# Tile 0 activation quantisation split between the Vector and Scalar engines, with the matching semaphore counts and the Scalar engine's opening order

A Trainium2 kernel in raw Bass, reviewed for correctness before it was run.

## The reference

~~~python
import numpy as np
import jax
import jax.numpy as jnp
def _softmax(x, axis=-1):
    return jax.nn.softmax(x, axis=axis)
def _gelu(x):
    return jax.nn.gelu(x, approximate=True)
def _silu(x):
    return jax.nn.silu(x)
def _sigmoid(x):
    return jax.nn.sigmoid(x)
def _layernorm(x, axis=-1, eps=1e-05):
    m = jnp.mean(x, axis=axis, keepdims=True)
    v = jnp.var(x, axis=axis, keepdims=True)
    return (x - m) / jnp.sqrt(v + eps)
def _scatter_add(tgt, idx, src, axis=0):
    return tgt.at[idx].add(src)
def _segment_sum(src, seg, n):
    return jax.ops.segment_sum(src, seg, n)
kernel_name = 'mk_flamingo_gated_d1_seqx_r2_026acd'
def setup_inputs(seed: int=0):
    np.random.seed(seed)
    _w = jnp.asarray
    def _rec_inputs():
        import jax
        import jax.numpy as jnp
        _rk = jax.random.key(seed)
        x = -0.000125 + 0.9999 * jax.random.normal(jax.random.fold_in(_rk, 1), (2, 1024, 2048), jnp.float32)
        _lenS = 1024 - jax.random.randint(jax.random.fold_in(_rk, 7), (2,), 0, max(1, 1024 // 4) + 1, jnp.int32)
        _lenS2 = 2048 - jax.random.randint(jax.random.fold_in(_rk, 8), (2,), 0, max(1, 2048 // 4) + 1, jnp.int32)
        _ctx_4096P = jax.random.normal(jax.random.fold_in(_rk, 11), (2, 16, 2048), jnp.float32)
        _ctx_4096c = jax.random.dirichlet(jax.random.fold_in(_rk, 511), 0.3 * jnp.ones((16,), jnp.float32), (2, 2048))
        _ctx_4096t = jnp.einsum('bsk,bkd->bsd', _ctx_4096c, _ctx_4096P)
        _ctx_4096t = _ctx_4096t * jax.lax.rsqrt(jnp.mean(jnp.square(_ctx_4096t)) + 1e-12) * 0.953939
        ctx_4096 = -5.72187e-05 + 0.999849 * (_ctx_4096t + 0.3 * jax.random.normal(jax.random.fold_in(_rk, 611), (2, 2048, 2048), jnp.float32))
        _g = jax.random.normal(jax.random.fold_in(_rk, 9001), (2, 1), jnp.float32)
        _g = jnp.sign(_g) * jnp.maximum(jnp.abs(_g), 1.0) + (_g == 0) * 1.0
        g_xattn = _g[0]
        g_ffn = _g[1]
        return (x, ctx_4096, g_xattn, g_ffn)
    x, ctx_4096, g_xattn, g_ffn = _rec_inputs()
    def _L0_xattn_setup():
        import jax, jax.numpy as jnp
        import numpy as np
        QMIN = 0.0
        QMAX = 255.0
        def fake_quant(x, scale, zp):
            s = scale.reshape(())
            z = zp.reshape(())
            q = jnp.clip(jnp.round(x / s + z), QMIN, QMAX)
            return (q - z) * s
        key = jax.random.key(seed)
        k1, k2 = jax.random.split(key)
        B, M, K, N = (4, 1024, 2048, 2048)
        x1 = jax.random.normal(k1, (B, M, K), dtype=jnp.float32)
        x2 = jax.random.normal(k2, (B, K, N), dtype=jnp.float32)
        x1_scale = jnp.full((1,), 8.0 / 255.0, dtype=jnp.float32)
        x1_zp = jnp.full((1,), 128.0, dtype=jnp.float32)
        x2_scale = jnp.full((1,), 8.0 / 255.0, dtype=jnp.float32)
        x2_zp = jnp.full((1,), 128.0, dtype=jnp.float32)
        return {'x1': x1, 'x2': x2, 'x1_scale': x1_scale, 'x1_zp': x1_zp, 'x2_scale': x2_scale, 'x2_zp': x2_zp}
    _L0_xattn_all = _L0_xattn_setup()
    _L0_xattn_in = {k: v for k, v in _L0_xattn_all.items() if k in ('x1_scale', 'x1_zp', 'x2_scale', 'x2_zp')}
    del _L0_xattn_all
    def _L0_ffn_setup():
        import jax, jax.numpy as jnp
        import numpy as np
        OUT, IN, RANK = (2048, 2048, 512)
        B, T = (4, 2048)
        key = jax.random.key(seed)
        kx, ku, ks, kv = jax.random.split(key, 4)
        x = jax.random.normal(kx, (B, T, IN), dtype=jnp.float32)
        U = jax.random.normal(ku, (OUT, RANK), dtype=jnp.float32) / np.sqrt(OUT)
        S = jax.random.uniform(ks, (RANK,), dtype=jnp.float32, minval=0.1, maxval=10.0)
        S = jnp.sort(S)[::-1]
        V = jax.random.normal(kv, (IN, RANK), dtype=jnp.float32) / np.sqrt(IN)
        return {'x': x, 'U': U, 'S': S, 'V': V}
    _L0_ffn_all = _L0_ffn_setup()
    _L0_ffn_in = {k: v for k, v in _L0_ffn_all.items() if k in ('U', 'S', 'V')}
    del _L0_ffn_all
    return {'x': x, 'ctx_4096': ctx_4096, 'g_xattn': g_xattn, 'g_ffn': g_ffn, 'L0_xattn_x1_scale': _L0_xattn_in['x1_scale'], 'L0_xattn_x1_zp': _L0_xattn_in['x1_zp'], 'L0_xattn_x2_scale': _L0_xattn_in['x2_scale'], 'L0_xattn_x2_zp': _L0_xattn_in['x2_zp'], 'L0_ffn_U': _L0_ffn_in['U'], 'L0_ffn_S': _L0_ffn_in['S'], 'L0_ffn_V': _L0_ffn_in['V']}
def reference(x, ctx_4096, g_xattn, g_ffn, L0_xattn_x1_scale, L0_xattn_x1_zp, L0_xattn_x2_scale, L0_xattn_x2_zp, L0_ffn_U, L0_ffn_S, L0_ffn_V):
    import jax
    import jax.numpy as jnp
    def _L0_xattn_ref(x1, x2, x1_scale, x1_zp, x2_scale, x2_zp):
        import jax, jax.numpy as jnp
        import numpy as np
        QMIN = 0.0
        QMAX = 255.0
        def fake_quant(x, scale, zp):
            s = scale.reshape(())
            z = zp.reshape(())
            q = jnp.clip(jnp.round(x / s + z), QMIN, QMAX)
            return (q - z) * s
        q1 = fake_quant(x1, x1_scale, x1_zp)
        q2 = fake_quant(x2, x2_scale, x2_zp)
        return jnp.matmul(q1, q2)
    def _L0_ffn_ref(x, U, S, V):
        import jax, jax.numpy as jnp
        import numpy as np
        OUT, IN, RANK = (2048, 2048, 512)
        B, T = (4, 2048)
        weight = U * S[None, :] @ V.T
        return jnp.einsum('bti,oi->bto', x, weight)
    x = x + jnp.tanh(g_xattn[0]) * _L0_xattn_ref(_layernorm(x, axis=-1), ctx_4096, L0_xattn_x1_scale, L0_xattn_x1_zp, L0_xattn_x2_scale, L0_xattn_x2_zp)
    x = x + jnp.tanh(g_ffn[0]) * _L0_ffn_ref(_layernorm(x, axis=-1), L0_ffn_U, L0_ffn_S, L0_ffn_V)
    return x
_drawn_inputs = setup_inputs
def setup_inputs(seed=0):
    import zlib
    import numpy as np
    out = dict(_drawn_inputs(seed))
    spreads = {}
    factors = {}
    for name, (base, spread) in spreads.items():
        noise = np.random.default_rng([zlib.crc32(name.encode()), seed]).standard_normal(out[name].shape)
        drawn = base * np.exp(spread * noise) if base else spread * noise
        out[name] = jnp.asarray(drawn.astype(out[name].dtype))
    for name, factor in factors.items():
        out[name] = (out[name] * factor).astype(out[name].dtype)
    return out
~~~

## The kernel before

This version passed the check below.

Parts that the change does not touch are left out, as marked.

~~~python
import concourse.bass as bass
from concourse import mybir
from contextlib import ExitStack
def gated_block_program(nc, x, ctx_in, params, U_t, S, V, out):
    f32, bf16, f16 = mybir.dt.float32, mybir.dt.bfloat16, mybir.dt.float16
    i32, u8 = mybir.dt.int32, mybir.dt.uint8
    ALU, ACT, AX = mybir.AluOpType, mybir.ActivationFunctionType, mybir.AxisListType
    P = 128
    NB, SEQ, D = x.shape
    RANK = V.shape[1]
    KT = D // P
    RT = RANK // P
    W = 512
    HW = 1024
    NQ = D // W
    TB = SEQ // P
    NT = NB * TB
    CK = 2
    CQ = KT // CK
    CB = NQ * CQ
    R = 4
    G = 3
    NST = 10
    CG = 4
    GW = P // CG
    H_PE = (5, 6, 7)
    X_PE = TB - 1
    NU8 = 8
    EPS = 1e-5
    MAGIC = 1.5 * 2.0 ** 23
    XS = 2.0 ** 9
    WS = 2.0 ** 14
    HS = 2.0 ** -15
# ... lines 34 to 39 left out
    with es:
        def sb(name, shape, dt):
            return es.enter_context(nc.sbuf_tensor(name, shape, dt))
        def sem(name):
            return es.enter_context(nc.semaphore(name))
        q2 = sb("q2", [P, NQ, KT, W], bf16)
        v_hl = sb("v_hl", [P, KT, 2, W], f16)
        u_hl = sb("u_hl", [P, NQ, RT, 2, W], f16)
        ring = sb("ring", [P, R, D], f32)
        corr = sb("corr", [P, D], f32)
        qn = sb("qn", [P, D], bf16)
        qT = sb("qT", [P, 2, KT, P], bf16)
        xn = sb("xn", [P, HW], f32)
        xs = sb("xs", [P, 2, 2, HW], f16)
        xT = sb("xT", [P, 2, 2, KT // 2, P], f16)
        hbuf = sb("hbuf", [P, 2, 2 * RT, P], f16)
# ... lines 56 to 63 left out
        st2 = sb("st2", [P, R, NQ, 6], f32)
        ln1 = sb("ln1", [P, 2, 10], f32)
        ln2 = sb("ln2", [P, 2, 10], f32)
        r1p = sb("r1p", [P, R, NQ], f32)
# ... lines 68 to 72 left out
        bank = [es.enter_context(nc.psum_tensor(f"bank{i}", [P, W], f32)) for i in range(8)]
        hs, hT = hbuf[:, 0, :, :], hbuf[:, 1, :, :]
        x_u8 = qn[:, HW:D].bitcast(u8)
        s_all = corr[:, 3 * W:3 * W + RANK]
        v_raw = u_hl[:, :, :, :, :].rearrange("p n r a w -> p (n r) (a w)").bitcast(f32)
        junk = hT.rearrange("p k w -> p (k w)").bitcast(bf16)
        flat2 = lambda a: a.rearrange("p a w -> p (a w)")
        v_room = v_hl[:, :, :, :].rearrange("p k a w -> p k (a w)").bitcast(f32)
        q2_room = q2[:, :, :, :].rearrange("p n k w -> p n (k w)").bitcast(f32)\
            .rearrange("p n (s a w) -> p n s a w", s=4, a=CK)
        stages = [v_room[:, CK * i:CK * i + CK, :] for i in range(8)] + [stage[:, i, :, :] for i in range(2)]
        xT_q = lambda g: xT[:, g, :, :, :].rearrange("p a k w -> p (a k) w").bitcast(bf16)
        q_in = {0: qT[:, 1, :, :], 1: xT_q(0), 2: xT_q(1)}
        qT_of = lambda t: q_in[t] if t < G else qT[:, (t + 1) % 2, :, :]
        hT_of = lambda u: hT if u < NT - 1 else qT[:, 1, 0:2 * RT, :].bitcast(f16)
        u_homes = [(qn[:, :].bitcast(f32), flat2(qT[:, 1, :, :]).bitcast(f32)),
                   (flat2(v_raw[:, 3 * NQ:3 * NQ + 2, :]), flat2(v_raw[:, 3 * NQ + 2:KT, :])),
                   (flat2(stage[:, 0, :, :]), flat2(stage[:, 1, :, :])),
                   (flat2(u8r[:, 0:4, :]).bitcast(f32), flat2(u8r[:, 4:8, :]).bitcast(f32))]
        u_half = lambda n, i: u_homes[n][i]
        u_raw = lambda n, r: u_homes[n][r // 2][:, r % 2 * W:(r % 2 + 1) * W]
        (C_R1, C_R2, C_C1, C_C2, C_NC1, C_NC2, _, C_F2, C_TG1, C_TG2, C_AF1, C_AF2, C_A, C_AFF,
         C_SMAX, C_SMIN, C_TV, C_EPS, C_WARM) = [const[:, i:i + 1] for i in range(19)]
        C_R, C_C, C_NC, C_F, C_TG, C_AF = [const[:, i:i + 2] for i in range(0, 12, 2)]
        P_S1, P_S2, P_Z1, P_Z2 = [par[:, i:i + 1] for i in range(4)]
        P_S, P_Z, P_G, s_col = par[:, 0:2], par[:, 2:4], par[:, 4:6], par[:, 6:6 + RT]
        par_in = sem("par_in")
        x_in = [[sem(f"x_in{i}_{n}") for n in range(NQ)] for i in range(R)]
        s_in = sem("s_in")
        stage_in = [sem(f"stage_in{i}") for i in range(NST)]
        room_in = [sem(f"room_in{i}") for i in range(4)]
        spare_in = {k: sem(f"spare_in_{k}") for k in ("xn", "qn", "corr0", "corr1")}
        v_in = [sem(f"v_in{i}") for i in range(CQ)]
        u_in = [sem(f"u_in{n}") for n in range(NQ)]
        qT_in = sem("qT_in")
        xT_in = [sem(f"xT_in{g}") for g in range(2)]
        hT_in = sem("hT_in")
        hT_written = sem("hT_written")
        hT_copied = sem("hT_copied")
        xT_written = sem("xT_written")
        xT_copied = sem("xT_copied")
        ident_free = sem("ident_free")
        y_stored = [[sem(f"y_stored{i}_{n}") for n in range(NQ)] for i in range(R)]
        setup_ready = sem("setup_ready")
        ident_ready = sem("ident_ready")
        tanh_ready = sem("tanh_ready")
        small = sem("small")
        ratio_ready = sem("ratio_ready")
        centre_ready = sem("centre_ready")
        const_ready = sem("const_ready")
        smax_ready = sem("smax_ready")
        ctx_u8 = sem("ctx_u8")
        ctx_u8_dve = sem("ctx_u8_dve")
        ctx_u8_pool = sem("ctx_u8_pool")
        q2_pool = sem("q2_pool")
        q2_dve = sem("q2_dve")
        colsum_done = sem("colsum_done")
        parts_ready = sem("parts_ready")
        colsum_summed = sem("colsum_summed")
        corr_ready = sem("corr_ready")
        st_done = sem("st_done")
        var1_ready = sem("var1_ready")
        root1_ready = sem("root1_ready")
        var2_ready = sem("var2_ready")
        root2_ready = sem("root2_ready")
        ln2_ready = sem("ln2_ready")
        q_u8 = sem("q_u8")
        qn_ready = sem("qn_ready")
        row_ready = sem("row_ready")
        t_written = sem("t_written")
        t_read = sem("t_read")
        x1_row = sem("x1_row")
        x1_pre = sem("x1_pre")
        s1_done = sem("s1_done")
        x1_ready = sem("x1_ready")
        st2_ready = sem("st2_ready")
        xn_ready = sem("xn_ready")
        xs_hi = sem("xs_hi")
        xs_lo = sem("xs_lo")
        mm3_half = sem("mm3_half")
        mm3_done = sem("mm3_done")
        h_hi = sem("h_hi")
        h_lo = sem("h_lo")
        y_done = sem("y_done")
        y_ready = sem("y_ready")
        sq_done = sem("sq_done")
        norm_sum = sem("norm_sum")
        norm_total = sem("norm_total")
        norm_root = sem("norm_root")
        norm_ready = sem("norm_ready")
        split_hi = sem("split_hi")
        split_lo = sem("split_lo")
        xt = lambda t: ring[:, t % R, :]
        xq = lambda t, n: ring[:, t % R, n * W:(n + 1) * W]
        MIXED = [(6, 0), (6, 1), (7, 0), (6, 2), (6, 3), (7, 1), (7, 2), (7, 3)]
        unit = lambda t, n: G * n + t if t < G else 6 * NQ + MIXED.index((t, n)) if t in (6, 7) else NQ * t + n
        part_count = lambda t, h=1: 2 * t + h + 1 if t < G else 2 * G + t - G + 1
        WHOLE = (27, 31)
        POOL_WHOLE = (1, 2, 3, 4, 5)
        on_dve = lambda c: c in WHOLE or CQ <= c < CB and c % 2 == 1
        act_u8 = lambda c: c + 1 - sum(i <= c for i in WHOLE + POOL_WHOLE)
        dve_count = lambda c: sum(on_dve(i) for i in range(c + 1))
        pool_count = lambda c: c + 1 - dve_count(c)
        unit_bank = lambda t, n: bank[4 * (n % 2) + t] if t < G else bank[(unit(t, n) - NQ * G) % 3]
        colsum_bank = lambda b, n: bank[4 * (n % 2) + 3] if b == 0 else bank[n]
        h_bank = lambda u: bank[3 + u % 2]
        x_dma = lambda u: u + 1 - (u > X_PE)
        x_bank = lambda g, half: bank[(2 * g + half) % 3]
        h_dma = lambda u: u + 1 - sum(v <= u for v in H_PE)
        ident_h = ident_b[:, :].bitcast(f16)
        y_bank = lambda i: bank[5 + i % 3]
        chunk = lambda c: (c // CB, c % CB // CQ, c % CQ)
        q2_chunk = lambda c: flat2(q2[:, c % CB // CQ, CK * (c % CQ):CK * (c % CQ) + CK, :])
        KORD = [[12, 13, 14, 15, 8, 9, 10, 11], [0, 1, 2, 3, 4, 5, 6, 7]]
        VORD = [k // 2 for g in KORD for k in g[::2]]
        VP = KT // 2
        GROUPS = ((0, 1), (1, NQ + 1))
        xhalf = lambda t, g: ring[:, t % R, (1 - g) * HW:(2 - g) * HW]
        S1_END = lambda t: unit(t, NQ - 1) + 1
        stage0, stage1 = stages[8:10]
        room = [q2_room[:, 3, i, :, :] for i in range(4)]
        SPOT, used = {}, {}
        for c in range(CB):
            SPOT[c] = (stages[c % NST], stage_in[c % NST], c - NST)
        pair = lambda a: a.rearrange("p (a w) -> p a w", a=CK)
        PLACES = {"stage0": (stage0, stage_in[8]), "stage1": (stage1, stage_in[9]),
                  "xn": (pair(xn[:, :]), spare_in["xn"]), "qn": (pair(qn[:, :].bitcast(f32)), spare_in["qn"]),
                  "corr0": (pair(corr[:, 0:HW]), spare_in["corr0"]), "corr1": (pair(corr[:, HW:D]), spare_in["corr1"])}
        for i in range(4):
            PLACES[f"room{i}"] = (room[i], room_in[i])
        ORDER = ["stage0", "stage1"] * 5 + ["xn", "qn", "corr0", "corr1", "stage0", "stage1", "qn", "corr0", "corr1",
                                            "stage0", "stage1", "room0", "room1", "room2", "room3", "corr0", "corr1",
                                            "stage0", "stage1", "corr0", "corr1", "stage0"]
        for i, spot in enumerate(ORDER):
            SPOT[CB + i] = PLACES[spot] + (used.get(spot),)
            used[spot] = CB + i
        XN_CHUNK = CB + ORDER.index("xn")
        QN_CHUNK, CORR_CHUNK = used["qn"], max(used["corr0"], used["corr1"])
        LANDED = {c: 16 * sum(SPOT[i][1] is SPOT[c][1] for i in range(c + 1)) for c in range(2 * CB)}
        NEXT = {SPOT[c][2]: c for c in range(CB, 2 * CB) if SPOT[c][2] is not None}
        block = es.enter_context(nc.Block())
        @block.gpsimd
        def _(pool):
            def op2(c):
                b, n, i = chunk(c)
                if c in POOL_WHOLE:
                    pool.wait_ge(SPOT[c][1], LANDED[c])
                    nc.gpsimd.tensor_scalar(u8r[:, c % NU8, :], flat2(SPOT[c][0]), C_R2, P_Z2, ALU.mult, ALU.add)\
                        .then_inc(ctx_u8_pool, 1)
                    pool.wait_ge(ctx_u8_pool, POOL_WHOLE.index(c) + 1)
                else:
                    pool.wait_ge(ctx_u8, act_u8(c))
                if c == 0:
                    pool.wait_ge(centre_ready, 1)
                if b > 0:
                    pool.wait_ge(s1_done, unit(TB * b - 1, n) + 1)
                nc.gpsimd.tensor_scalar(q2_chunk(c), u8r[:, c % NU8, :], C_NC2, 1.0, ALU.add, ALU.mult)\
                    .then_inc(q2_pool, 1)
            def pre_row(t):
                pool.wait_ge(q_u8, part_count(t))
                pool.wait_ge(row_ready, t + 1)
                nc.gpsimd.tensor_scalar(xt(t), xt(t), bvec[:, t % R, 1:2], 1.0, ALU.add, ALU.mult).then_inc(x1_row, 1)
            def pre(t, n):
                pool.wait_ge(x1_row, t + 1)
                pool.wait_ge(corr_ready, NQ * (t // TB) + n + 1)
                nc.gpsimd.tensor_tensor(xq(t, n), xq(t, n), corr[:, n * W:(n + 1) * W], ALU.add).then_inc(x1_pre, 1)
            nc.gpsimd.memset(ident_b[:, :], 0.0).then_inc(setup_ready, 1)
            nc.gpsimd.memset(ones_f[:, :], 1.0).then_inc(setup_ready, 1)
            nc.gpsimd.memset(ones_b[:, :], 1.0).then_inc(setup_ready, 1)
            nc.gpsimd.memset(C_EPS, EPS).then_inc(setup_ready, 1)
            pool.wait_ge(setup_ready, 4)
            nc.gpsimd.affine_select(out=ident_b[:, :], in_=ident_b[:, :], compare_op=ALU.not_equal, fill=1.0,
                                    base=0, pattern=[[-1, P]], channel_multiplier=1).then_inc(ident_ready, 1)
            for c in range(CQ):
                if not on_dve(c):
                    op2(c)
            for n in range(NQ - 1):
                for i, c in enumerate(range(CQ * (n + 1), CQ * (n + 2), 2)):
                    op2(c)
                    if n == 0 and i < G:
                        pre_row(i)
                for t in range(G):
                    pre(t, n)
            for t in range(G):
                pre(t, NQ - 1)
            for t in range(G, NT):
                if t == TB:
                    for c in range(CB, 2 * CB):
                        op2(c)
                if t == G:
                    pool.wait_ge(t_written, 2 * G)
                    nc.gpsimd.memset(ident_h, 0.0).then_inc(ident_free, 1)
                    pool.wait_ge(ident_free, 1)
                    nc.gpsimd.affine_select(out=ident_h, in_=ident_h, compare_op=ALU.not_equal, fill=1.0, base=0,
                                            pattern=[[-1, P]], channel_multiplier=1).then_inc(ident_ready, 1)
                if t not in (6, 7):
                    pre_row(t)
                    for n in range(NQ):
                        pre(t, n)
                elif t == 6:
                    for v, n in MIXED:
                        if n == 0:
                            pre_row(v)
                        pre(v, n)
        @block.sync
        def _(sp):
# ... lines 279 to 293 left out
            def q_transpose(t):
                sp.wait_ge(qn_ready, part_count(t))
                if t > G:
                    sp.wait_ge(s1_done, S1_END(t - 2 if t > G + 1 else 0))
# ... lines 298 to 438 left out
        def _(pe):
            def q_pieces(t, h):
                if t == 2:
                    pe.wait_ge(t_read, h + 1)
                pe.wait_ge(qn_ready, part_count(t, h))
                dst = bank[4 + 2 * (t % 2) + h][:, :].bitcast(bf16)
                for k in range(8):
# ... lines 446 to 651 left out
            mm3(7)
            mm4(6)
            h_pieces(7)
            for n in range(NQ - 1):
                colsum(1, n)
            mm4(7)
            colsum(1, NQ - 1)
            s1_part(8, 0)
            colsum_total(NQ - 1)
            for n in range(1, NQ):
                s1_part(8, n)
            s1(9)
            mm3(8)
            s1(10)
            for u in range(TB, NT - 1):
                mm3(u + 1)
                mm4(u)
                if u + 3 < NT:
                    s1(u + 3)
            mm4(NT - 1)
        @block.scalar
        def _(act):
            def op1(c):
                act.wait_ge(SPOT[c][1], LANDED[c])
                if c >= NU8 and c < CB or c >= CB + NU8:
                    if on_dve(c - NU8):
                        act.wait_ge(q2_dve, dve_count(c - NU8))
                    else:
                        act.wait_ge(q2_pool, pool_count(c - NU8))
                nc.scalar.activation(u8r[:, c % NU8, :], flat2(SPOT[c][0]), ACT.Identity,
                                     bias=P_Z2, scale=C_R2).then_inc(ctx_u8, 1)
            def refill(c):
                b, n, i = chunk(c)
                if SPOT[c][2] is not None:
                    act.wait_ge(ctx_u8, act_u8(SPOT[c][2]))
                act.dma_start(SPOT[c][0], ctx_k[b, :, CK * i:CK * i + CK, n * W:(n + 1) * W]).then_inc(SPOT[c][1], 16)
            def stream(a, b):
                for i in range(a, b):
                    op1(CB + i)
                    if CB + i in NEXT:
                        refill(NEXT[CB + i])
            def op2(t):
                if t < G:
                    for h in range(2):
                        act.wait_ge(q_u8, part_count(t, h))
                        if h == 1:
                            act.wait_ge(qn_ready, part_count(t, 0))
                        nc.scalar.activation(qn[:, h * HW:(h + 1) * HW], x_u8[:, h * HW:(h + 1) * HW], ACT.Identity,
                                             bias=C_NC1, accum_out=r1p[:, t % R, h:h + 1]).then_inc(qn_ready, 1)
                else:
                    act.wait_ge(q_u8, part_count(t))
                    if t >= R:
                        act.wait_ge(row_ready, t - R + 1)
                    nc.scalar.activation(qn[:, :], x_u8, ACT.Identity, bias=C_NC1,
                                         accum_out=r1p[:, t % R, 0:1]).then_inc(qn_ready, 1)
            def qT_half(t, h):
                act.wait_ge(t_written, 2 * t + h + 1)
                nc.scalar.activation(qT_of(t)[:, 8 * h:8 * h + 8, :].rearrange("p k w -> p (k w)"),
                                     bank[4 + 2 * (t % 2) + h][:, :].bitcast(bf16), ACT.Copy).then_inc(t_read, 1)
            def root1(t):
                act.wait_ge(var1_ready, t + 1)
                nc.scalar.activation(ln1[:, t % 2, 3:4], ln1[:, t % 2, 1:2], ACT.Sqrt, bias=C_EPS).then_inc(root1_ready, 1)
            def root2(u):
                act.wait_ge(var2_ready, u + 1)
                nc.scalar.activation(ln2[:, u % 2, 3:4], ln2[:, u % 2, 1:2], ACT.Sqrt, bias=C_EPS).then_inc(root2_ready, 1)
            def weight_root(g):
                w0, w1 = GROUPS[g]
                act.wait_ge(norm_total, g + 1)
                nc.scalar.activation(wsc[:, 1, w0:w1], wsc[:, 0, w0:w1], ACT.Sqrt).then_inc(norm_root, 1)
            def x_hi_half(u, g):
                scale, bias = ln2[:, u % 2, 8:9], ln2[:, u % 2, 9:10]
                act.wait_ge(ln2_ready, u + 1)
                if u - 1 == X_PE:
                    act.wait_ge(xT_written, 2 * g + 2)
                elif u > 0:
                    act.wait_ge(xT_in[g], 16 * x_dma(u - 1))
                nc.scalar.activation(xs[:, g, 0, :], xhalf(u, g), ACT.Identity, bias=bias, scale=scale).then_inc(xs_hi, 1)
            def x_hi(u):
                x_hi_half(u, 0)
                x_hi_half(u, 1)
            def hid_hi(u):
                act.wait_ge(mm3_half, 2 * u + 2)
                if u - 1 in H_PE:
                    act.wait_ge(hT_written, H_PE.index(u - 1) + 1)
                elif u > 0:
                    act.wait_ge(hT_in, 16 * h_dma(u - 1))
                else:
                    act.wait_ge(s1_done, S1_END(G - 1))
                nc.scalar.activation(hs[:, 0:RT, :].rearrange("p k w -> p (k w)"), h_bank(u)[:, :], ACT.Copy, scale=HS)\
                    .then_inc(h_hi, 1)
            def hT_copy(u):
                act.wait_ge(hT_written, H_PE.index(u) + 1)
                act.wait_ge(y_done, NQ * u)
                nc.scalar.activation(hT[:, :, :].rearrange("p k w -> p (k w)"), h_bank(u)[:, :].bitcast(f16), ACT.Copy)\
                    .then_inc(hT_copied, 1)
            def column_parts(n):
                act.wait_ge(colsum_done, NQ + n + 1)
                act.wait_ge(x1_pre, unit(TB - 1, n) + 1)
                if n == 0:
                    act.wait_ge(ctx_u8, act_u8(CORR_CHUNK))
                nc.scalar.activation(corr[:, n * W:(n + 1) * W], colsum_bank(1, n)[:, :], ACT.Copy,
                                     scale=1.0 / GW).then_inc(parts_ready, 1)
            def column_correction(b, n):
                if b > 0:
                    act.wait_ge(colsum_summed, n + 1)
                else:
                    act.wait_ge(colsum_done, n + 1)
                    if n == 0:
                        act.wait_ge(const_ready, 1)
                    elif n == NQ - 1:
                        act.wait_ge(smax_ready, 1)
                nc.scalar.activation(corr[:, n * W:(n + 1) * W], colsum_bank(b, n)[:, :], ACT.Identity,
                                     bias=C_AFF, scale=C_AF1).then_inc(corr_ready, 1)
            squares = [0]
            def square(i, src):
                if squares[0]:
                    act.wait_ge(sq_done, squares[0])
                squares[0] += 1
                nc.scalar.activation(junk, src, ACT.Square, accum_out=ssq[:, i:i + 1]).then_inc(sq_done, 1)
            def v_square(j):
                act.wait_ge(v_in[j], 16)
                square(j, v_raw[:, 2 * j:2 * j + 2, :].rearrange("p k w -> p (k w)"))
            def u_squares(n):
                act.wait_ge(u_in[n], 32)
                for i in range(2):
                    square(8 + 2 * n + i, u_half(n, i))
            def v_high(i):
                act.wait_ge(norm_ready, 1)
                k = slice(2 * VORD[i], 2 * VORD[i] + 2)
                if i == 0:
                    act.wait_ge(ctx_u8, act_u8(CB - 1))
                    act.wait_ge(ctx_u8_dve, len(WHOLE))
                    act.wait_ge(ctx_u8_pool, len(POOL_WHOLE))
                nc.scalar.activation(v_hl[:, k, 0, :], v_raw[:, k, :], ACT.Copy, scale=wsc[:, 3, 0:1])\
                    .then_inc(split_hi, 1)
            def u_high(n):
                act.wait_ge(norm_ready, 2)
                act.wait_ge(split_lo, VP + RT * (0, 0, 0, 2)[n])
                for r in range(RT):
                    nc.scalar.activation(u_hl[:, n, r, 0, :], u_raw(n, r), ACT.Copy, scale=us_scale[:, n, r:r + 1])\
                        .then_inc(split_hi, 1)
            for n in (0, 1):
                act.dma_start(xq(0, n), x_rows[0:P, n * W:(n + 1) * W]).then_inc(x_in[0][n], 16)
            act.wait_ge(par_in, 16)
            nc.scalar.activation(C_TG, P_G, ACT.Tanh).then_inc(tanh_ready, 1)
            act.wait_ge(setup_ready, 4)
            nc.scalar.activation(C_WARM, C_EPS, ACT.Sqrt)
            root1(0)
            op1(0)
            act.wait_ge(centre_ready, 1)
            op2(0)
            qT_half(0, 0)
            root1(1)
            qT_half(0, 1)
            op2(1)
            qT_half(1, 0)
            root1(2)
            qT_half(1, 1)
            op1(6)
            op1(7)
            op2(2)
            qT_half(2, 0)
            op1(8)
            qT_half(2, 1)
            for c in range(9, 14):
                op1(c)
            column_correction(0, 0)
            for c in range(14, 20):
                op1(c)
            for c in range(20, 24):
                op1(c)
            column_correction(0, 1)
            op1(24)
            root1(3)
            op1(25)
            v_square(VORD[0])
            op1(26)
            op2(3)
            op1(28)
            column_correction(0, 2)
            v_square(VORD[1])
            op1(29)
            op1(30)
            for j in VORD[2:6]:
                v_square(j)
            column_correction(0, 3)
            for j in VORD[6:8]:
                v_square(j)
            root2(0)
            weight_root(0)
            x_hi(0)
            for i in range(VP):
                v_high(i)
# ... lines 845 to 941 left out
        def _(dve):
            ts, stt, tt = nc.vector.tensor_scalar, nc.vector.scalar_tensor_tensor, nc.vector.tensor_tensor
            smalls = [0]
            def step(ins):
                smalls[0] += 1
                ins.then_inc(small, 1)
                dve.wait_ge(small, smalls[0])
            def early(ins):
                smalls[0] += 1
                ins.then_inc(small, 1)
            def ratios():
                dve.wait_ge(par_in, 16)
                nc.vector.reciprocal(C_R, P_S).then_inc(ratio_ready, 1)
                dve.wait_ge(ratio_ready, 1)
                step(ts(C_C, P_Z, 0.0, 255.0, ALU.max, ALU.min))
                step(ts(C_C, C_C, MAGIC, None, ALU.add))
                step(ts(C_C, C_C, MAGIC, None, ALU.subtract))
                ts(C_NC, C_C, -1.0, None, ALU.mult).then_inc(centre_ready, 1)
                dve.wait_ge(centre_ready, 1)
            def constants():
                step(tt(C_F, P_Z, C_C, ALU.subtract))
                dve.wait_ge(tanh_ready, 1)
                step(ts(C_A, C_TG1, P_S1, P_S2, ALU.mult, ALU.mult))
                step(ts(C_AF, C_F, C_A, -1.0, ALU.mult, ALU.mult))
                ts(C_AFF, C_AF1, -float(D), C_F2, ALU.mult, ALU.mult).then_inc(const_ready, 1)
                dve.wait_ge(const_ready, 1)
            def largest_s():
                dve.wait_ge(s_in, 16)
                step(nc.vector.tensor_reduce(C_SMAX, s_all, AX.X, ALU.max))
                step(nc.vector.tensor_reduce(C_SMIN, s_all, AX.X, ALU.min))
                ts(C_SMAX, C_SMIN, -1.0, C_SMAX, ALU.mult, ALU.max).then_inc(smax_ready, 1)
                dve.wait_ge(smax_ready, 1)
            def sums1(t):
                for n in range(NQ):
                    dve.wait_ge(x_in[t % R][n], 16 * (t // R + 1))
                    ins = nc.vector.bn_stats(st1[:, n, :], xq(t, n))
                ins.then_inc(st_done, 1)
            def variance1(t):
                mean, var, neg, _, half_var = [ln1[:, t % 2, i:i + 1] for i in range(5)]
                dve.wait_ge(st_done, t + 1)
                nc.vector.bn_aggr(ln1[:, t % 2, 0:2], st1[:, :, :]).then_inc(var1_ready, 1)
                dve.wait_ge(var1_ready, t + 1)
                early(ts(neg, mean, -1.0, None, ALU.mult))
                early(ts(half_var, var, EPS, -0.5, ALU.add, ALU.mult))
            def quantise(t):
                neg, root, half_var, y, ratio, a, scale, bias = [ln1[:, t % 2, i:i + 1] for i in range(2, 10)]
                dve.wait_ge(root1_ready, t + 1)
                step(nc.vector.reciprocal(y, root))
                early(ts(ratio, y, C_R1, None, ALU.mult))
                step(ts(a, half_var, y, y, ALU.mult, ALU.mult))
                step(ts(scale, a, 1.5, ratio, ALU.add, ALU.mult))
                step(ts(bias, neg, scale, P_Z1, ALU.mult, ALU.add))
                if 0 < t <= G:
                    dve.wait_ge(t_written, 2 * t)
                elif t > G:
                    dve.wait_ge(qT_in, 16 * (t - G))
                if t == R:
                    dve.wait_ge(split_lo, VP + RT)
                if t == TB:
                    dve.wait_ge(ctx_u8, act_u8(QN_CHUNK))
                if t < G:
                    for h in range(2):
                        ts(x_u8[:, h * HW:(h + 1) * HW], ring[:, t % R, h * HW:(h + 1) * HW], scale, bias,
                           ALU.mult, ALU.add).then_inc(q_u8, 1)
                else:
                    ts(x_u8, xt(t), scale, bias, ALU.mult, ALU.add).then_inc(q_u8, 1)
            def row_correction(t):
                dve.wait_ge(qn_ready, part_count(t))
                if t >= R:
                    dve.wait_ge(x1_row, t - R + 1)
                if t < G:
                    ins = ts(bvec[:, t % R, 1:2], r1p[:, t % R, 0:1], r1p[:, t % R, 1:2], C_AF2, ALU.add, ALU.mult)
                else:
                    ins = ts(bvec[:, t % R, 1:2], r1p[:, t % R, 0:1], C_AF2, None, ALU.mult)
                ins.then_inc(row_ready, 1)
            def op2(c):
                if c in WHOLE:
                    dve.wait_ge(SPOT[c][1], LANDED[c])
                    if c >= NU8:
                        dve.wait_ge(q2_dve, dve_count(c - NU8))
                    ts(u8r[:, c % NU8, :], flat2(SPOT[c][0]), C_R2, P_Z2, ALU.mult, ALU.add).then_inc(ctx_u8_dve, 1)
                    dve.wait_ge(ctx_u8_dve, WHOLE.index(c) + 1)
                else:
                    dve.wait_ge(ctx_u8, act_u8(c))
                ts(q2_chunk(c), u8r[:, c % NU8, :], C_NC2, None, ALU.add).then_inc(q2_dve, 1)
            def x1_unit(t, n):
                i = unit(t, n)
                dve.wait_ge(x1_pre, i + 1)
                dve.wait_ge(s1_done, i + 1)
                stt(xq(t, n), unit_bank(t, n)[:, :], C_A, xq(t, n), ALU.mult, ALU.add).then_inc(x1_ready, 1)
                dve.wait_ge(x1_ready, i + 1)
                nc.vector.bn_stats(st2[:, t % R, n, :], xq(t, n)).then_inc(st2_ready, 1)
            def x1_units(t, ns):
                for n in ns:
                    x1_unit(t, n)
            def variance2(u):
                mean, var, neg, _, half_var = [ln2[:, u % 2, i:i + 1] for i in range(5)]
                dve.wait_ge(st2_ready, S1_END(u))
                if u >= 2:
                    dve.wait_ge(xs_hi, 2 * (u - 1))
                nc.vector.bn_aggr(ln2[:, u % 2, 0:2], st2[:, u % R, :, :]).then_inc(var2_ready, 1)
                dve.wait_ge(var2_ready, u + 1)
                early(ts(neg, mean, -1.0, None, ALU.mult))
                early(ts(half_var, var, EPS, -0.5, ALU.add, ALU.mult))
            def scale2(u):
                neg, root, half_var, y, scaled, a, scale, bias = [ln2[:, u % 2, i:i + 1] for i in range(2, 10)]
                dve.wait_ge(root2_ready, u + 1)
                step(nc.vector.reciprocal(y, root))
                early(ts(scaled, y, XS, None, ALU.mult))
                step(ts(a, half_var, y, y, ALU.mult, ALU.mult))
                step(ts(scale, a, 1.5, scaled, ALU.add, ALU.mult))
                ts(bias, neg, scale, None, ALU.mult).then_inc(ln2_ready, 1)
            def stats2(u):
                variance2(u)
                scale2(u)
            def x_lo_half(u, g):
                mean, scale = ln2[:, u % 2, 0:1], ln2[:, u % 2, 8:9]
                if 2 * u + g > 0:
                    dve.wait_ge(xs_lo, 2 * u + g)
                if u == 6 and g == 0:
                    dve.wait_ge(ctx_u8, act_u8(XN_CHUNK))
                ts(xn[:, :], xhalf(u, g), mean, scale, ALU.subtract, ALU.mult).then_inc(xn_ready, 1)
                dve.wait_ge(xn_ready, 2 * u + g + 1)
                dve.wait_ge(xs_hi, 2 * u + g + 1)
# ... lines 1066 to 1075 left out
            def hid_lo(u):
                dve.wait_ge(h_hi, u + 1)
                flat = lambda a: a.rearrange("p k w -> p (k w)")
                stt(flat(hs[:, RT:2 * RT, :]), h_bank(u)[:, :], HS, flat(hs[:, 0:RT, :]), ALU.mult, ALU.subtract)\
                    .then_inc(h_lo, 1)
            def y_unit(u, n):
                i = NQ * u + n
                dve.wait_ge(y_done, i + 1)
                stt(xq(u, n), y_bank(i)[:, :], cy[:, n:n + 1], xq(u, n), ALU.mult, ALU.add).then_inc(y_ready, 1)
            def y_units(u):
                for n in range(NQ):
                    y_unit(u, n)
            def norm_sum_up(g):
# ... lines 1089 to 1092 left out
                else:
                    sums = bank[7][:, 8:16].rearrange("p (n a) -> p n a", a=2)
                nc.vector.tensor_reduce(wsc[:, 0, w0:w1], sums, AX.X, ALU.add).then_inc(norm_total, 1)
            def norm(g):
                w0, w1 = GROUPS[g]
                root, power, scale = [wsc[:, i, w0:w1] for i in range(1, 4)]
                dve.wait_ge(norm_root, g + 1)
                step(ts(root, root, C_SMAX if g else 1.0, 1e-30, ALU.mult, ALU.max))
                step(ts(power.bitcast(i32), root.bitcast(i32), 0x7F800000, None, ALU.bitwise_and))
                step(nc.vector.reciprocal(scale, power))
                step(ts(scale, scale, WS, None, ALU.mult))
                if g == 0:
                    step(ts(C_TV, power, 1.0 / (XS * HS * WS * WS), None, ALU.mult))
                    ts(C_TV, C_TV, C_TG2, None, ALU.mult).then_inc(norm_ready, 1)
                else:
                    step(ts(cy[:, :], power, C_TV, None, ALU.mult))
                    for n in range(NQ):
                        ins = ts(us_scale[:, n, :], s_col, wsc[:, 3, 1 + n:2 + n], None, ALU.mult)
# ... lines 1111 to 1303 left out
_SCALARS = ['L0_xattn_x1_scale', 'L0_xattn_x2_scale', 'L0_xattn_x1_zp', 'L0_xattn_x2_zp', 'g_xattn', 'g_ffn']
_OUTS = [((2, 1024, 2048), 'float32')]
def kernel(**inputs):
# ... lines 1307 to 1312 left out
    S = _np.asarray(inputs['L0_ffn_S'])
# ... lines 1314 to 1316 left out
    for name, a in (('x', inputs['x']), ('ctx_4096', inputs['ctx_4096']), ('params', params),
# ... lines 1318 to 1320 left out
        args.append(nc.dram_tensor(f"in_{name}_dram", a.shape, _mybir.dt.from_np(a.dtype), kind="ExternalInput").ap())
    for i, (shape, dtype) in enumerate(_OUTS):
        dt = _mybir.dt.from_np(_np.dtype(dtype))
        args.append(nc.dram_tensor(f"out_{i}_dram", shape, dt, kind="ExternalOutput").ap())
# ... lines 1325 to 1328 left out
~~~

## The change

The first row tile's quantisation is on the critical path at start-up, so its two column halves are now produced in parallel. The Vector engine keeps the first half. The Scalar engine computes the second as one Identity activation, using the per-row scale and bias that the Vector engine publishes through `quant_ready`. A new semaphore, `q_u8_act`, announces the Scalar half, and `q_dve` renumbers the waits on `q_u8` to allow for the one increment it no longer gets. The first context chunk's `op1(0)` moves ahead of `root1(0)`, filling the Scalar engine's wait for the first variance.

~~~diff
--- before.py
+++ after.py
@@ -136,8 +136,10 @@
         var2_ready = sem("var2_ready")
         root2_ready = sem("root2_ready")
         ln2_ready = sem("ln2_ready")
         q_u8 = sem("q_u8")
+        quant_ready = sem("quant_ready")
+        q_u8_act = sem("q_u8_act")
         qn_ready = sem("qn_ready")
         row_ready = sem("row_ready")
         t_written = sem("t_written")
         t_read = sem("t_read")
@@ -166,8 +168,9 @@
         xq = lambda t, n: ring[:, t % R, n * W:(n + 1) * W]
         MIXED = [(6, 0), (6, 1), (7, 0), (6, 2), (6, 3), (7, 1), (7, 2), (7, 3)]
         unit = lambda t, n: G * n + t if t < G else 6 * NQ + MIXED.index((t, n)) if t in (6, 7) else NQ * t + n
         part_count = lambda t, h=1: 2 * t + h + 1 if t < G else 2 * G + t - G + 1
+        q_dve = lambda t, h=1: part_count(t, h) - ((t, h) != (0, 0))
         WHOLE = (27, 31)
         POOL_WHOLE = (1, 2, 3, 4, 5)
         on_dve = lambda c: c in WHOLE or CQ <= c < CB and c % 2 == 1
         act_u8 = lambda c: c + 1 - sum(i <= c for i in WHOLE + POOL_WHOLE)
@@ -228,9 +231,11 @@
                     pool.wait_ge(s1_done, unit(TB * b - 1, n) + 1)
                 nc.gpsimd.tensor_scalar(q2_chunk(c), u8r[:, c % NU8, :], C_NC2, 1.0, ALU.add, ALU.mult)\
                     .then_inc(q2_pool, 1)
             def pre_row(t):
-                pool.wait_ge(q_u8, part_count(t))
+                pool.wait_ge(q_u8, q_dve(t))
+                if t == 0:
+                    pool.wait_ge(q_u8_act, 1)
                 pool.wait_ge(row_ready, t + 1)
                 nc.gpsimd.tensor_scalar(xt(t), xt(t), bvec[:, t % R, 1:2], 1.0, ALU.add, ALU.mult).then_inc(x1_row, 1)
             def pre(t, n):
                 pool.wait_ge(x1_row, t + 1)
@@ -692,19 +697,27 @@
                         refill(NEXT[CB + i])
             def op2(t):
                 if t < G:
                     for h in range(2):
-                        act.wait_ge(q_u8, part_count(t, h))
+                        if (t, h) == (0, 1):
+                            act.wait_ge(q_u8_act, 1)
+                        else:
+                            act.wait_ge(q_u8, q_dve(t, h))
                         if h == 1:
                             act.wait_ge(qn_ready, part_count(t, 0))
                         nc.scalar.activation(qn[:, h * HW:(h + 1) * HW], x_u8[:, h * HW:(h + 1) * HW], ACT.Identity,
                                              bias=C_NC1, accum_out=r1p[:, t % R, h:h + 1]).then_inc(qn_ready, 1)
                 else:
-                    act.wait_ge(q_u8, part_count(t))
+                    act.wait_ge(q_u8, q_dve(t))
                     if t >= R:
                         act.wait_ge(row_ready, t - R + 1)
                     nc.scalar.activation(qn[:, :], x_u8, ACT.Identity, bias=C_NC1,
                                          accum_out=r1p[:, t % R, 0:1]).then_inc(qn_ready, 1)
+            def quantise_half():
+                scale, bias = [ln1[:, 0, i:i + 1] for i in (8, 9)]
+                act.wait_ge(quant_ready, 1)
+                nc.scalar.activation(x_u8[:, HW:D], ring[:, 0, HW:D], ACT.Identity, bias=bias, scale=scale)\
+                    .then_inc(q_u8_act, 1)
             def qT_half(t, h):
                 act.wait_ge(t_written, 2 * t + h + 1)
                 nc.scalar.activation(qT_of(t)[:, 8 * h:8 * h + 8, :].rearrange("p k w -> p (k w)"),
                                      bank[4 + 2 * (t % 2) + h][:, :].bitcast(bf16), ACT.Copy).then_inc(t_read, 1)
@@ -795,10 +808,11 @@
             act.wait_ge(par_in, 16)
             nc.scalar.activation(C_TG, P_G, ACT.Tanh).then_inc(tanh_ready, 1)
             act.wait_ge(setup_ready, 4)
             nc.scalar.activation(C_WARM, C_EPS, ACT.Sqrt)
+            op1(0)
             root1(0)
-            op1(0)
+            quantise_half()
             act.wait_ge(centre_ready, 1)
             op2(0)
             qT_half(0, 0)
             root1(1)
@@ -989,9 +1003,13 @@
                 step(nc.vector.reciprocal(y, root))
                 early(ts(ratio, y, C_R1, None, ALU.mult))
                 step(ts(a, half_var, y, y, ALU.mult, ALU.mult))
                 step(ts(scale, a, 1.5, ratio, ALU.add, ALU.mult))
-                step(ts(bias, neg, scale, P_Z1, ALU.mult, ALU.add))
+                if t == 0:
+                    ts(bias, neg, scale, P_Z1, ALU.mult, ALU.add).then_inc(quant_ready, 1)
+                    dve.wait_ge(quant_ready, 1)
+                else:
+                    step(ts(bias, neg, scale, P_Z1, ALU.mult, ALU.add))
                 if 0 < t <= G:
                     dve.wait_ge(t_written, 2 * t)
                 elif t > G:
                     dve.wait_ge(qT_in, 16 * (t - G))
@@ -999,9 +1017,9 @@
                     dve.wait_ge(split_lo, VP + RT)
                 if t == TB:
                     dve.wait_ge(ctx_u8, act_u8(QN_CHUNK))
                 if t < G:
-                    for h in range(2):
+                    for h in range(1 if t == 0 else 2):
                         ts(x_u8[:, h * HW:(h + 1) * HW], ring[:, t % R, h * HW:(h + 1) * HW], scale, bias,
                            ALU.mult, ALU.add).then_inc(q_u8, 1)
                 else:
                     ts(x_u8, xt(t), scale, bias, ALU.mult, ALU.add).then_inc(q_u8, 1)
~~~

## The check

The check is the build for the chip, then a run in the instruction-level simulator with its race detector on. The run must end, and the outputs must be finite and agree with the reference within bounds. The ways it can end:

A. it passes
B. a data race: two accesses to the same memory (SBUF, PSUM or DRAM) that nothing orders, a PSUM bank conflict among them
C. a semaphore race: a wait that different increments can meet, or an increment or clear that is not ordered with a wait and can change what the wait sees
D. deadlock or hang: instructions wait on each other for ever, whether the build finds the cycle, the simulator stops, or the run times out
E. NaN or inf turns up in an output or on the way
F. wrong values: finite, but they differ from the reference by more than the check allows
G. a read of memory that was never written or still holds another tile's data, or an access out of bounds
H. the build refuses the kernel: no space, an operand or instruction that the hardware rules do not allow, or a check of the builder such as low-precision accumulation
I. the chip stops the program with an error

## The review, before the run

**Scalar engine opening order (least trust).** The old order was `root1(0)`, `op1(0)`, `act.wait_ge(centre_ready, 1)`. The new one is `op1(0)`, `root1(0)`, `quantise_half()`, then the centre wait.

`op1(0)` runs `bias=P_Z2, scale=C_R2`. `P_Z2` comes from the parameter DMA and is covered by `act.wait_ge(par_in, 16)`. `C_R2` is column 1 of `const`, written on the Vector engine by `nc.vector.reciprocal(C_R, P_S).then_inc(ratio_ready, 1)`.

Before `op1(0)` the Scalar engine now waits on three things:
- `par_in`, raised by a DMA.
- `setup_ready` at 4, raised by the four Pool memsets.
- `SPOT[0][1]`, which is `stage_in[0]` at 16, raised by the context DMA.

None of these is raised by the Vector engine. `op1` itself holds no wait on `ratio_ready` or `centre_ready`; its only other wait is for `c >= NU8`.

In the old order, `root1(0)` first waited `var1_ready >= 1`. With `ratios()` ahead of `variance1(0)` on the Vector queue, that wait also ordered the reciprocal before the read of `C_R2`. The swap removes that edge. `centre_ready` would also give it, but that wait comes later.

The reciprocal and the Scalar read therefore touch the same 4 bytes per partition with nothing between them. In time, the small parameter load probably lands well before the 512 KiB chunk (128 × 2 × 512 × 4 bytes), so the value is likely right. The race detector judges ordering rather than luck.

The one escape is the omitted sync code: the DMA into stage 0 might wait on a Vector semaphore. Chunk 0 is the first use of that stage (`c - NST` is negative), so no reuse wait is needed there.

**Counts of `q_u8`.** Tile 0 now gives one increment, tiles 1 and 2 two each, later tiles one each. `q_dve(0,0)=1`, `q_dve(0,1)=1`, `q_dve(1,0)=2`, `q_dve(1,1)=3`, `q_dve(2,1)=5`, `q_dve(3)=6`. The cumulative increments match. The visible users, `pre_row` and the Scalar `op2`, were both converted.

**`quant_ready` and `q_u8_act`.** Each gets one increment and is waited at 1. No second producer exists, so no wait is ambiguous. The Vector engine still waits for its own bias through `quant_ready`.

**Reads of `quantise_half`.** Scale and bias are `ln1[:, 0, 8]` and `[..., 9]`, the same columns as in `quantise`. The scale was retired by `step` before the bias was issued. The `ring[:, 0, HW:D]` loads were waited by `sums1(0)`, so `quant_ready` carries that order too. `quantise(2)` rewrites these columns only after `root1_ready >= 3`, which follows this read on the Scalar engine. Safe.

**`x_u8` inside `qn`.** The second half occupies `qn` columns 1536 to 2047. Scalar `op2(0)` with h=0 writes columns 0 to 1023, so it does not touch that half. For h=1 it waits `q_u8_act` and the first `qn_ready`, and then expands in place as before. `quantise(1)` overwrites `x_u8` after `t_written >= 2`. Safe.

**`ring` tile 0.** `pre_row(0)` rewrites the row in place. It now waits for `q_u8`, `q_u8_act` and `row_ready`, so both quantising reads are finished. Safe.

**Deadlock.** `op1(0)` needs only its DMA. `root1(0)` then needs `var1_ready`, and `quantise_half` needs `quant_ready`, which needs `root1_ready`. No cycle is visible.

**Resources and operands.** Two more semaphores bring the total to roughly 130. An activation writing uint8 with pointer scale and bias already exists in `op1`. PSUM is untouched.

**Numerics.** The Trainium skill's page "ScalarE: Activation LUTs" describes scale and bias as one fused multiply-add. The Vector form may round differently, so at most a rare value moves by one quantisation step.

Chances: A 0.17, B 0.74, C 0.02, D 0.02, E 0.01, F 0.01, G 0.02, H 0.01, I 0.00.

Forecast: B.

## The result

The version failed with a data race.

~~~text
RaceCondition: Single-core race (core 0)
READ(const) without proper synchronization with prior op WRITE(const) which is DVE instruction #1, but this READ is only synchronized with DVE instructions through #0.
Prior Instruction I-4798 : DVE Reciprocal wait:S[par_in]>=16 out=[dt.float32@const_set:[[24, 128], [1, 2]]] in=[dt.float32@par_set:[[10, 128], [1, 2]]]  update:S[ratio_ready]++1
Current Instruction I-4173 : ACT Activation wait:S[stage_in0]>=16 out=[dt.uint8@u8r_set:[[8192, 128], [1, 1024]]] in=[dt.float32@v_hl_set:[[8192, 128], [1, 1024]], dt.float32@par_set+3:[[10, 128], [1, 1]], dt.float32@const_set+1:[[24, 128], [1, 1]], 0] func=ActivationFunctionType.Identity  update:S[ctx_u8]++1
~~~

## The repair

A later version passed the same check. Against the failing version:

~~~diff
--- before.py
+++ after.py
@@ -803,18 +803,19 @@
                 for r in range(RT):
                     nc.scalar.activation(u_hl[:, n, r, 0, :], u_raw(n, r), ACT.Copy, scale=us_scale[:, n, r:r + 1])\
                         .then_inc(split_hi, 1)
             for n in (0, 1):
                 act.dma_start(xq(0, n), x_rows[0:P, n * W:(n + 1) * W]).then_inc(x_in[0][n], 16)
             act.wait_ge(par_in, 16)
             nc.scalar.activation(C_TG, P_G, ACT.Tanh).then_inc(tanh_ready, 1)
             act.wait_ge(setup_ready, 4)
             nc.scalar.activation(C_WARM, C_EPS, ACT.Sqrt)
+            act.wait_ge(ratio_ready, 1)
             op1(0)
             root1(0)
             quantise_half()
             act.wait_ge(centre_ready, 1)
             op2(0)
             qT_half(0, 0)
             root1(1)
             qT_half(0, 1)
             op2(1)
~~~

## Why

The fault is the swap in the Scalar engine's opening sequence. The old order was `root1(0)`, then `op1(0)`. The changed order is `op1(0)`, `root1(0)`, `quantise_half()`.

`op1(0)` runs an Identity activation with `bias=P_Z2, scale=C_R2`. `C_R2` is column 1 of `const`. It is written on the Vector engine by `nc.vector.reciprocal(C_R, P_S).then_inc(ratio_ready, 1)`.

The tool message identifies both sides:
- The writer is `DVE Reciprocal` with `update:S[ratio_ready]++1`, output `const_set` with two columns, numbered DVE instruction #1.
- The reader is an ACT activation that waits `S[stage_in0]>=16`, writes `u8r_set` with no column offset and reads `const_set+1`. `LANDED[0]` is 16, slot `0 % NU8` is 0, and the source is in `v_hl`, as `stages[0]` is. That is `op1(0)`.

Before that read, the Scalar engine has waited for `par_in` (a DMA), `setup_ready` at 4 (four Pool memsets) and `stage_in[0]` (a DMA). None of them is raised by the Vector engine. `par_in` does not help either, because the reciprocal and the Scalar engine both start from it. Hence the message's "only synchronized with DVE instructions through #0", when #1 was needed.

The old order hid the need for a wait. `root1(0)` begins with `act.wait_ge(var1_ready, t + 1)`, here 1. `var1_ready` is raised by `bn_aggr`. The message numbers the reciprocal DVE #1, so `bn_aggr` comes later on that queue. `ratios()` also holds `dve.wait_ge(ratio_ready, 1)` right after the reciprocal. `var1_ready` at 1 therefore implied a finished reciprocal, and `op1(0)` inherited that order without stating it. Moving `op1(0)` ahead of `root1(0)` removed the only edge. `act.wait_ge(centre_ready, 1)` would give the same order, but it stands after `op1(0)`.

The repair is one line, `act.wait_ge(ratio_ready, 1)`, placed before `op1(0)`. The reciprocal itself raises `ratio_ready`, so the wait orders the write before the read. This cures the fault and does not merely quiet the checker. Later readers of `C_R2` on the Scalar queue come behind the same wait. The new order of `op1(0)` before `root1(0)` is kept, since the wait asks only for the reciprocal and not for the first tile's statistics.

The remaining changes have nothing to do with the fault. `quant_ready`, `q_u8_act`, `q_dve`, `quantise_half` and the shortened Vector loop all stand unaltered in the version that passed. On the Pool engine, `C_R2` is read for chunks 1 to 5, and `op2(0)` comes first there with `pool.wait_ge(centre_ready, 1)`, so that path was already ordered.

The evidence does not settle which value the activation read in the failing run. The message reports missing order, not a stale value. It also does not show whether the reorder saves time once the new wait is in place.

## On a chip

It could do harm: if the context chunk arrives and the activation starts before the reciprocal lands, chunk 0 is quantised with whatever `const` held before. The code makes that look unlikely, because the reciprocal is numbered #1 on the Vector engine and its printed wait is on `par_in`, while the Scalar engine first runs Tanh and Sqrt and waits for the chunk. This rests on the code, the message and on the Trainium skill's page "Trainium Architecture — The Big Picture", which says engines are ordered only by semaphores and that unsynchronised access to the same memory is a real hazard; nothing was run on a chip.

## The review in hindsight

The review named the cause and the letter. The deciding step was to list each semaphore that the Scalar engine had waited on before `op1(0)`, write down who raises it, and conclude "None of these is raised by the Vector engine." It then asked what the old order had supplied and found it in the `var1_ready` wait of `root1(0)`.

It left one escape open: a Vector-dependent wait in the left-out sync code before the first stage-0 load. The message closes it, since the read had no credit for the reciprocal at all. Its assumption that `ratios()` runs ahead of `variance1(0)` is also confirmed, because the reciprocal is DVE instruction #1.

Its clearances of the new semaphores, the `q_u8` renumbering and the shared `qn` bytes agree with the repaired version, which passed with those parts unchanged.

## What to carry to other kernels

When a call is moved earlier on one engine, list the waits it used to stand behind and, for each operand, find which of them ordered its writer. A wait placed for one datum can cover others through the producer's queue order and its own waits (here `dve.wait_ge(ratio_ready, 1)`), and that cover can go when the order changes. Small constants used as scale or bias operands deserve this check as much as large tiles. If the cover is lost, wait on the producing instruction's own semaphore, as the repair does with `ratio_ready`.
